# A change to a kernel

A Trainium2 kernel in raw Bass. Each change is traced through the code before it is run; then its result is given, and at the end why.

## The inputs

The reference program's inputs, by name, type and shape:

~~~text
x: float32 [16, 128, 128]
ctx_1024: float32 [16, 128, 128]
L0_xattn_Wq: float32 [16, 128, 64]
L0_xattn_Wk: float32 [16, 128, 64]
L0_xattn_Wv: float32 [16, 128, 64]
L0_xattn_Wo: float32 [1024, 128]
L0_ffn_w_gate: float32 [352, 128]
L0_ffn_w_up: float32 [352, 128]
L0_ffn_w_down: float32 [128, 352]
L1_xattn_Wq: float32 [128, 1024]
L1_xattn_Wk: float32 [128, 1024]
L1_xattn_Wv: float32 [128, 1024]
L1_xattn_Wk_ip: float32 [128, 1024]
L1_xattn_Wv_ip: float32 [128, 1024]
L1_xattn_Wo: float32 [1024, 128]
L1_xattn_bo: float32 [128]
L1_ffn_rw1: float32 [128, 512]
L1_ffn_rb1: float32 [512]
L1_ffn_rw2: float32 [512, 8]
L1_ffn_rb2: float32 [8]
L1_ffn_w1: float32 [8, 128, 512]
L1_ffn_b1: float32 [8, 512]
L1_ffn_w2: float32 [8, 512, 128]
L1_ffn_b2: float32 [8, 128]
~~~

## The kernel

This version passes the check below. Parts that the changes do not touch are left out, as marked.

~~~python
import math
from contextlib import ExitStack
import concourse.bass as bass
from concourse import mybir
ALU = mybir.AluOpType
ACT = mybir.ActivationFunctionType
AX_X = mybir.AxisListType.X
F32 = mybir.dt.float32
F32R = mybir.dt.float32r
I32 = mybir.dt.int32
U32 = mybir.dt.uint32
P = 128
B, S, D = 16, 128, 128
H, HD = 16, 64
INNER = H * HD
PAIR = 2
GROUPS = B // PAIR
HB = 4
BLOCKS = H // HB
STEPS = BLOCKS * 2
TILES = HB * HD // P
TEXT = 77
# ... lines 23 to 25 left out
E, HID, TOPK = 8, 512, 2
KT_HID = HID // P
QUAD = 4
QUADS = B // QUAD
# ... lines 30 to 41 left out
NT = TOPK * B * S // P + E - 1
PARTS = [(0, PAIR), (PAIR, PAIR), (QUAD, QUAD), (2 * QUAD, QUAD), (3 * QUAD, QUAD)]
UNITS = [(0, QUAD), (QUAD, QUAD), (2 * QUAD, QUAD), (3 * QUAD, PAIR), (3 * QUAD + PAIR, PAIR)]
EARLY_U = 3
EARLY_ROWS = TOPK * UNITS[EARLY_U][0] * S
NT_EARLY = -((E * (P - 1) - EARLY_ROWS) // P)
SPARE = E - 1
RW_GROUPS = GROUPS // 2
ROW = D + 1
# ... lines 51 to 56 stand in the diff
    keep = ExitStack()
    def sem(name):
        return keep.enter_context(nc.semaphore(name))
# ... lines 60 to 63 left out
    with keep:
        x_sb = sbuf("x_sb", [P, B, D])
# ... lines 66 to 107 left out
        xn_sb = [sbuf(f"xn_sb{i}", [P, QUAD, D], F32, mem) for i in range(2)]
# ... lines 109 to 114 left out
        ysum = sbuf("ysum", [P, B, TOPK, D])
# ... lines 116 to 157 left out
        gate_p = sbuf("gate_p", [P, 4, B])
# ... lines 159 to 184 left out
        scores = [sbuf(f"scores{i}", [P, HB, S], F32, mem) for i in range(4)]
# ... lines 186 to 190 left out
        neg_max = sbuf("neg_max", [P, 4, 2, HB], F32, mem)
        sums = sbuf("sums", [P, 4, 2, HB], F32, mem)
# ... lines 193 to 195 left out
        ps_scores = psum_banks(["ps_s0", "ps_s1"], mem)
# ... lines 197 to 208 left out
        py = psum_banks(["py0", "py1"], mem)
# ... lines 210 to 237 left out
        s_y = [sem(f"y_loaded{q}") for q in range(QUADS)]
        class Chain:
# ... lines 240 to 246 left out
            def link(self, ins):
                ins.then_inc(self.sem, 1)
                self.n = self.n + 1
                self.eng.wait_ge(self.sem, self.n)
        def wait_pos(eng, s, n):
            if not isinstance(n, int) or n > 0:
                eng.wait_ge(s, n)
# ... lines 254 to 260 stand in the diff
               "v_ready", "q_copied", "k_copied", "v_copied", "ctx_staged", "max_ready", "sum_ready",
               "w_quant", "wT_ready", "w_hi", "w_lo", "centerA", "msA", "rstdA", "xq", "tA", "hiA", "loA", "gate",
               "tanh", "gate_read", "up", "h", "hq", "hT", "hT_copied", "down", "x_ffn", "centerC", "msC", "rstdC", "xnC",
               "tC", "hiC", "loC", "centerD", "msD", "rstdD", "xnD", "tD", "hiD", "loD")}
        NG = 2 * GROUPS
        SEGS = [[(0, S)], [(0, TEXT), (TEXT, S)]]
# ... lines 267 to 275 left out
        FFN_FROM, FFN_TO = 2 * STEPS, (NG - 1) * STEPS - 4
        D_AT = [(81, 83, 84, 85), (91, 93, 94, 95), (101, 103, 104, 105), (106, 107, 108, 109), (111, 112, 113, 114),
                (116, 117, 118, 119), (124, 125, 126, 127), (NG * STEPS + 4,)]
        BIAS_AT = 98
        ROUTE_FROM = (114, 117, 120, NG * STEPS)
        LIST_AT = ROUTE_FROM[EARLY_U - 1] + 4
        TAIL = NG * STEPS + 2
        def d_at(N):
            for d, at in enumerate(D_AT):
                if N in at:
                    return {"s": 4 + at.index(N), "d": d}
            return {"s": None, "d": None}
        def routes(N):
            return [(u, N - at) for u, at in enumerate(ROUTE_FROM) if 0 <= N - at <= 4]
# ... lines 290 to 299 left out
        def trunk(eng, step):
            def at(G, s):
                N = G * STEPS + s
                step(G, G % GROUPS, s, G // GROUPS, 1 if G > GROUPS else 0, first=G == 0, last=G == NG - 1,
                     nxt=1 if G >= GROUPS - 1 else 0, f=ffn_at(N), fd=d_at(N))
            for N in range(TAIL):
                G = min(N // STEPS, NG - 1)
                at(G, N - G * STEPS)
            return lambda N: at(NG - 1, N - (NG - 1) * STEPS)
# ... lines 309 to 332 left out
        def quad(q):
            return slice(q * QUAD, (q + 1) * QUAD)
# ... lines 335 to 368 left out
        def part_high(act, p):
            act.wait_ge(s_ctxp, p + 1)
            nc.scalar.activation(ctx_view(ctxT_hi, p), ctx_psum(p), ACT.Copy).then_inc(s_ctx_hi, 1)
            act.wait_ge(NS["xnT"], p + 1)
            nc.scalar.activation(xnT_hi[:, span(p), :], xn_psum(p), ACT.Copy).then_inc(NS["hi"], 1)
        def w0_high(act, j):
            i, cols = w0_half(j)
            act.wait_ge(s_w0[j], 16)
            nc.scalar.activation(l0_hi[:, i, cols], w_raw[i][:, cols], ACT.Copy).then_inc(s_split0_hi, 1)
# ... lines 378 to 385 left out
        def statistics(dve, p):
            b0, nb = PARTS[p]
            dve.wait_ge(s_x[p], 16)
            for b in range(b0, b0 + nb):
                ins = nc.vector.bn_stats(stats[:, b, :], x_sb[:, b, :])
            ins.then_inc(norm_chain, 1)
            dve.wait_ge(norm_chain, 2 * p + 1)
            for b in range(b0, b0 + nb):
                ins = nc.vector.bn_aggr(mean_var[:, b, :], stats[:, b, :])
            ins.then_inc(norm_chain, 1)
            dve.wait_ge(norm_chain, 2 * p + 2)
            nc.vector.tensor_scalar(rstd[:, span(p)], mean_var[:, span(p), 1], EPS, None,
                                    ALU.add).then_inc(NS["stats"], 1)
        def normalise(dve, p):
            b0, nb = PARTS[p]
            dve.wait_ge(NS["rstd"], p + 1)
            for b in range(b0, b0 + nb):
                ins = nc.vector.tensor_scalar(xn_sb[p % 2][:, b - b0, :], x_sb[:, b, :], mean_var[:, b, 0:1],
# ... lines 404 to 417 left out
        def setup_vector(dve):
            statistics(dve, 0)
            normalise(dve, 0)
            w0_low(dve, 0)
            part_low(dve, 0)
# ... lines 423 to 428 stand in the diff
            b0, nb = PARTS[p]
            wait_pos(pool, NS["xnT"], p - 1)
            nc.gpsimd.tensor_tensor(xn_sb[p % 2][:, 0:nb, :], x_sb[:, span(p), :],
                                    over_width(mean_var[:, span(p), 0], nb), ALU.subtract).then_inc(NS["centred"], 1)
        def scale_part(pool, p):
            b0, nb = PARTS[p]
            pool.wait_ge(NS["rstd"], p + 1)
            pool.wait_ge(NS["centred"], p)
            nc.gpsimd.tensor_tensor(xn_sb[p % 2][:, 0:nb, :], xn_sb[p % 2][:, 0:nb, :],
                                    over_width(rstd[:, span(p)], nb), ALU.mult).then_inc(NS["xn"], 1)
        def rstd_part(pool, p):
            pool.wait_ge(NS["stats"], p + 1)
            nc.gpsimd.tensor_tensor(rstd[:, span(p)], rstd[:, span(p)], minus_half[:, span(p)],
                                    ALU.pow).then_inc(NS["rstd"], 1)
        def weights_transpose(pe, N):
            if N in WT_AT[:2]:
                i = WT_AT.index(N)
                pe.wait_ge(SS["w_quant"], i + 1)
                pe.wait_ge(s_ctx_lo if i else NS["lo"], len(PARTS))
                for t, (r0, rn) in enumerate(FT):
                    ins = nc.tensor.transpose(pf[i][:, r0:r0 + rn], fw_raw[0:rn, i, t, :], ident[0:rn, 0:rn])
                ins.then_inc(SS["wT_ready"], 1)
            if N == WT_AT[2]:
                pe.wait_ge(SS["w_quant"], 3)
                pe.wait_ge(SS["w_lo"], 1)
                for t, (r0, rn) in enumerate(FT):
                    ins = nc.tensor.transpose(pf[0][0:rn, t * P:(t + 1) * P], dw_raw[:, r0:r0 + rn], ident[:, :])
                ins.then_inc(SS["wT_ready"], 1)
        def weights_high(act, N):
            if N in WT_AT[:2]:
                i = WT_AT.index(N)
                act.wait_ge(SS["wT_ready"], i + 1)
                nc.scalar.activation(guT_hi[:, i, :], pf[i][:, 0:FF], ACT.Copy).then_inc(SS["w_hi"], 1)
            if N == WT_AT[2]:
                act.wait_ge(SS["wT_ready"], 3)
                for t, (r0, rn) in enumerate(FT):
                    ins = nc.scalar.activation(dnT[0:rn, t, :], pf[0][0:rn, t * P:(t + 1) * P], ACT.Copy)
                ins.then_inc(SS["w_hi"], 1)
        def weights_low(dve, N):
            if N in WT_LOW:
                i = WT_LOW.index(N)
# ... lines 470 to 472 left out
        def trunk_tensor(pe):
# ... lines 474 to 619 left out
            def ranks(u, with_totals):
# ... lines 621 to 635 left out
                if with_totals:
                    pe.wait_ge(MS["counted"], u + 1)
                    ins = nc.tensor.matmul(pf[1][:, QUAD * E:(QUAD + 1) * E], ones_pp[:, :], counts[:, u, :],
# ... lines 639 to 668 left out
            def step(G, g, s, lay, prev, first=False, last=False, nxt=None, f=None, fd=None):
# ... lines 670 to 673 left out
                if s < STEPS:
                    hb, par = s // 2, s % 2
                    m = G * BLOCKS + hb
                    if par == 0:
                        pe.wait_ge(SS["q_copied"], m + 1)
                        pe.wait_ge(SS["k_copied"], k_upto(m + 1))
                    if par == 0:
                        l2 = prev if s < 2 else lay
# ... lines 682 to 688 stand in the diff
                                for half in range(2):
                                    rows = slice(HD * half, HD * half + HD)
                                    ins = nc.tensor.matmul(ps_scores[half][:, j * S:(j + 1) * S],
                                                           QT[hb % 2][rows, t, bb, :], k_home(m)[rows, t, bb, :],
                                                           start=True, stop=True)
                                    if j == HB - 1:
# ... lines 695 to 697 left out
                if s < STEPS:
                    if par == 1:
                        project_v(m, G, hb, lay, last and hb == BLOCKS - 1)
                    elif hb + 1 < BLOCKS:
                        project_q(m + 1, g, hb + 1, lay)
                        project_k(m + 1, g, hb + 1, lay)
                    elif not last:
# ... lines 705 to 718 left out
                if (s >= 2 or not first) and s - 2 < STEPS:
                    pe.wait_ge(SS["probs_ready"], n - 1)
# ... lines 721 to 725 left out
                    for j in range(HB):
# ... lines 727 to 730 left out
                if s % 2 == 0 and (s >= 4 or not first) and s < STEPS + 4:
# ... lines 732 to 736 left out
                    for bb in range(PAIR):
                        for t in range(TILES):
                            for par in range(2):
                                i = t * 2 + par
                                ins = nc.tensor.matmul(
                                    ps_heads[par * HD:(par + 1) * HD, (bb * TILES + t) * S:(bb * TILES + t + 1) * S],
# ... lines 743 to 772 left out
        def trunk_scalar(act):
            def copy_q(m, hb):
                act.wait_ge(SS["q_ready"], m + 1)
                nc.scalar.activation(QT[hb % 2][:, :, :, :].rearrange("p t b s -> p (t b s)"),
                                     q_bank(m)[:, :], ACT.Copy,
                                     scale=float(HD) ** -0.5).then_inc(SS["q_copied"], 1)
            def copy_k(m, hb):
                if m < GROUPS * BLOCKS:
                    act.wait_ge(SS["k_ready"], m + 1)
                    nc.scalar.activation(KT[hb % 2][:, :, :, :],
                                         k_bank(m, 0)[:, :].rearrange("p (t s b) -> p t b s", t=TILES, b=PAIR),
                                         ACT.Copy).then_inc(SS["k_copied"], 1)
# ... lines 785 to 794 left out
            def mean_square(g, which, src, name):
                act.wait_ge(SS["center" + name], g + 1)
                wait_pos(act, SS["rstd" + name], 2 * g - 1)
                for b in range(PAIR):
                    ins = nc.scalar.activation(fsq[:, b, :], src[:, b, :], ACT.Square, scale=float(D) ** -0.5,
                                               accum_out=fms[:, which, b:b + 1])
                ins.then_inc(SS["ms" + name], 1)
            def high(g, bank, name):
                act.wait_ge(SS["t" + name], g + 1)
                nc.scalar.activation(xnT_hi[:, bass.ds(g * PAIR, PAIR), :],
                                     bank[:, 0:PAIR * S].rearrange("p (b s) -> p b s", b=PAIR),
                                     ACT.Copy).then_inc(SS["hi" + name], 1)
# ... lines 807 to 811 left out
            def slot(s, n, a, c):
                if s == 0 and a is not None:
                    act.wait_ge(SS["tA"], a + 1)
                    wait_pos(act, SS["up"], a)
                    nc.scalar.activation(fqT_hi[:, :, :].rearrange("p b s -> p (b s)"), pf[0][:, 0:PAIR * S],
                                         ACT.Copy).then_inc(SS["hiA"], 1)
                if s == 2 and c is not None:
                    for b in range(PAIR):
# ... lines 820 to 824 left out
                        nc.scalar.activation(hqT[0:FT[2][1], b, 2, :], pf[b][0:FT[2][1], 2 * S:3 * S],
                                             ACT.Copy).then_inc(SS["hT_copied"], 1)
                if s == 4 and a is not None:
                    act.wait_ge(SS["gate"], a + 1)
                    wait_pos(act, SS["h"], a)
                    for b in range(PAIR):
                        ins = nc.scalar.activation(silu_h[:, b, :], pf[b][:, 0:FF], ACT.Tanh, scale=0.5)
# ... lines 832 to 834 left out
            def router_half(u, k):
# ... lines 836 to 838 left out
                nc.scalar.activation(hidT[k][:, :, :].rearrange("p b s -> p (b s)"), pf[0][:, :], ACT.Identity,
                                     bias=rbT[:, 1, k:k + 1], scale=0.5).then_inc(MS["r_half"], 1)
# ... lines 841 to 844 left out
            def router_silu(u, k):
# ... lines 846 to 849 left out
                nc.scalar.activation(hidT[k][:, 0:nb, :].rearrange("p b s -> p (b s)"), pf[k % 2][:, 0:nb * S], ACT.Silu,
                                     bias=rbT[:, 0, k:k + 1]).then_inc(MS["r_silu"], 1)
# ... lines 852 to 865 left out
            def copy_heads(s, G, first):
                if (s >= 4 or not first) and s < STEPS + 4:
# ... lines 868 to 870 left out
                    nc.scalar.activation(headsT[:, :, :, :].rearrange("p b t s -> p (b t s)"),
                                         ps_heads[:, :], ACT.Copy).then_inc(SS["heads_copied"], 1)
            def copy_probs(n, s, G, first):
                if (s >= 2 or not first) and s - 2 < STEPS:
                    act.wait_ge(SS["pT_ready"], n - 1)
                    wait_pos(act, SS["heads_ready"], G * BLOCKS + (s - 6) // 2 + 1)
                    nc.scalar.activation(probsT[(s - 2) % 4][:, :, :].rearrange("p h s -> p (h s)"),
                                         ps_pT[:, :], ACT.Copy).then_inc(SS["pT_copied"], 1)
# ... lines 879 to 884 stand in the diff
                    if par == 0 and (hb + 1 < BLOCKS or not last):
                        copy_q(m + 1, (hb + 1) % BLOCKS)
                early_slot(**f)
                if fd["s"] == 6:
                    mean_square(fd["d"], 2, fz, "D")
# ... lines 890 to 896 stand in the diff
                    if par == 1:
                        act.wait_ge(SS["v_ready"], m + 1)
                        wait_pos(act, SS["heads_ready"], m - 1)
                        nc.scalar.activation(V[hb % 2][:, :, :].rearrange("p b d -> p (b d)"),
                                             v_bank(m)[:, :], ACT.Copy).then_inc(SS["v_copied"], 1)
                    if lay == 0:
                        act.wait_ge(SS["max_ready"], n + 1)
                        for j in range(HB):
# ... lines 905 to 912 stand in the diff
                for p, t in parts_at(n):
                    if t == 3:
                        part_high(act, p)
# ... lines 916 to 922 stand in the diff
                if fd["s"] == 7:
                    high(fd["d"], ps_pT, "D")
# ... lines 925 to 935 left out
        def trunk_vector(dve):
            chain = Chain(dve, "t_chain")
            def update_x(mr, g):
# ... lines 939 to 942 left out
                xs = x_sb[:, bass.ds(g * PAIR, PAIR), :]
                nc.vector.tensor_tensor(xs, ps_heads[:, 0:PAIR * D].rearrange("p (b d) -> p b d", b=PAIR), xs,
                                        ALU.add).then_inc(SS["x_updated"], 1)
            def over_keys(v, width):
                return v.rearrange("p (h a) -> p h a", a=1).broadcast_to([P, HB, width])
# ... lines 948 to 1009 left out
            def center(which, dst, xs, name):
                chain.need()
                nc.vector.scalar_tensor_tensor(out=dst[:, :, :], in0=bc_d(fmean[:, which, :]), scalar=-1.0 / D,
                                               in1=xs, op0=ALU.mult, op1=ALU.add).then_inc(SS["center" + name], 1)
# ... lines 1014 to 1028 left out
            def x_plus(c):
                if c is not None:
                    dve.wait_ge(SS["down"], c + 1)
                    nc.vector.tensor_tensor(x_of(c), pf[1][:, 0:PAIR * D].rearrange("p (b d) -> p b d", b=PAIR),
                                            x_of(c), ALU.add).then_inc(SS["x_ffn"], 1)
            def slot(s, part, n=None, a=None, c=None, d=None):
# ... lines 1035 to 1103 left out
                if a is not None:
                    if at == (4, 3):
                        dve.wait_ge(SS["tanh"], a + 1)
                        for b in range(PAIR):
                            ins = nc.vector.scalar_tensor_tensor(out=silu_h[:, b, :], in0=silu_h[:, b, :], scalar=1.0,
                                                                 in1=pf[b][:, 0:FF], op0=ALU.add, op1=ALU.mult)
# ... lines 1110 to 1125 left out
            def bank_of(par):
                return ps_scores[par][:, :].rearrange("p (h s) -> p h s", h=HB)
            def masked_scores(n, s):
                dve.wait_ge(SS["scores_ready"], n + 1)
                wait_pos(dve, SS["probs_ready"], n - 3)
                nc.vector.tensor_tensor(scores[s % 4][:, :, :], bank_of(s % 2),
                                        causal[:, :].rearrange("p (a s) -> p a s", a=1).broadcast_to([P, HB, S]),
                                        ALU.add).then_inc(SS["masked"], 1)
            def row_max(s, src, lay):
                for i, (k0, k1) in enumerate(SEGS[lay]):
                    ins = nc.vector.tensor_reduce(neg_max[:, s % 4, i, :], src[:, :, k0:k1], AX_X, ALU.max,
# ... lines 1137 to 1153 stand in the diff
                wait_pos(dve, SS["probs_ready"], n - 3)
                dve.wait_ge(SS["max_ready"], n + 1)
                for i, (k0, k1) in enumerate(SEGS[1]):
                    ins = nc.vector.tensor_tensor(scores[s % 4][:, :, k0:k1], bank_of(s % 2)[:, :, k0:k1],
                                                  over_keys(neg_max[:, s % 4, i, :], k1 - k0), ALU.add)
                ins.then_inc(SS["shifted"], 1)
            def step(G, g, s, lay, prev, first=False, last=False, nxt=None, f=None, fd=None):
                n = G * STEPS + s
                def part(i):
                    if i == 0:
                        weights_low(dve, n)
                    if i in (2, 3) and QUANT_FROM <= n < QUANT_TO:
                        now = [k for k in range(21) if QUANT_FROM + k * (QUANT_TO - QUANT_FROM) // 21 == n]
# ... lines 1167 to 1179 stand in the diff
                p4, before = (s - 1) % 4, prev if s == 0 else lay
                has_sums = (s >= 1 or not first) and s - 1 < STEPS
                if has_sums and s % 2 == 0:
                    exp_sums(n, p4, before)
# ... lines 1184 to 1188 left out
                if s < STEPS and s % 2 == 0:
                    if lay == 0:
                        masked_scores(n, s)
                        if has_sums:
                            invert_sums(n, p4, before)
                        masked_scores(n + 1, s + 1)
                        for par in range(2):
                            dve.wait_ge(SS["masked"], n + par + 1)
                            row_max(s + par, scores[(s + par) % 4][:, :, :], lay)
                    else:
                        dve.wait_ge(SS["scores_ready"], n + 1)
                        row_max(s, bank_of(0), lay)
                        if has_sums:
# ... lines 1202 to 1209 stand in the diff
                part(1)
                for u, t in routes(n):
                    route(u, t)
                if n == LIST_AT:
                    early_list()
                if has_sums and (s % 2 == 1 or s >= STEPS):
                    invert_sums(n, p4, before)
# ... lines 1217 to 1232 left out
            def router_product(q, k):
                dve.wait_ge(MS["r_tanh"], q * KT_HID + k + 1)
                nc.vector.scalar_tensor_tensor(out=hidT[k][:, :, :], in0=r_tanh[k % 2][:, :, :], scalar=1.0,
                                               in1=hidT[k][:, :, :], op0=ALU.add, op1=ALU.mult).then_inc(MS["r_silu"], 1)
            def choose(u):
                b0, nb = UNITS[u]
                if u == 0:
                    dve.wait_ge(MS["const"], 3)
                    chain.link(nc.vector.tensor_tensor(
# ... lines 1242 to 1245 left out
                chain.link(nc.vector.tensor_tensor(
                    logits[:, bs, :], pf[1][:, 0:nb * E].rearrange("p (b e) -> p b e", b=nb),
                    rb2_bc[:, :].rearrange("p (a e) -> p a e", a=1).broadcast_to([P, nb, E]), ALU.add))
                for b in range(b0, b0 + nb):
                    ins = nc.vector.max(top_val[:, b, :], logits[:, b, :])
                chain.link(ins)
                for b in range(b0, b0 + nb):
                    ins = nc.vector.max_index(top_idx[:, b, :], top_val[:, b, :], logits[:, b, :])
                chain.link(ins)
                chain.link(nc.vector.tensor_copy(idx_f[:, bs, :], top_idx[:, bs, 0:TOPK]))
                chain.link(nc.vector.tensor_tensor(
                    pick[:, 0:nb, :, :], idx_f[:, bs, :].rearrange("p b (j a) -> p b j a", a=1)
                    .broadcast_to([P, nb, TOPK, E]),
                    iota_e[:, :].rearrange("p (a c e) -> p a c e", a=1, c=1).broadcast_to([P, nb, TOPK, E]),
                    ALU.is_equal))
                wait_pos(dve, MS["rank"], u)
                nc.vector.tensor_tensor(chosen[:, 0:nb, :], pick[:, 0:nb, 0, :], pick[:, 0:nb, 1, :],
                                        ALU.add).then_inc(MS["chosen"], 1)
                dve.wait_ge(MS["chosen"], u + 1)
                by_e = chosen[:, 0:nb, :].rearrange("p b e -> p e b")
                if u > 0:
                    chain.link(nc.vector.tensor_reduce(tiles_e[:, :], by_e, AX_X, ALU.add))
                    dve.wait_ge(MS["counted"], u)
                    nc.vector.tensor_tensor(counts[:, u, :], counts[:, u - 1, :], tiles_e[:, :],
                                            ALU.add).then_inc(MS["counted"], 1)
                else:
                    nc.vector.tensor_reduce(counts[:, 0, :], by_e, AX_X, ALU.add).then_inc(MS["counted"], 1)
# ... lines 1273 to 1296 left out
            def finish_list(i0, n, cum, step_e, first_of):
# ... lines 1298 to 1302 left out
                nc.vector.scalar_tensor_tensor(out=tile_row[:, at], in0=tile_f[:, 0, at], scalar=float(REGION),
                                               in1=tile_f[:, 2, at], op0=ALU.mult, op1=ALU.add).then_inc(MS["list"], 1)
# ... lines 1305 to 1336 left out
        def trunk_gpsimd(pool):
            def stage(G, g, lay):
                if lay == 0:
                    pool.wait_ge(s_ctx_lo, part_of(g) + 1)
                for i, (k0, k1) in enumerate(SEGS[lay]):
                    for st, src in ((st_hi, ctxT_hi), (st_lo, ctxT_lo)):
                        ins = nc.gpsimd.tensor_copy(st[i][:, :, k0:k1],
                                                    src[:, bass.ds(g, 1), k0:k1, :].rearrange("p g s b -> p (g b) s"))
                ins.then_inc(SS["ctx_staged"], 1)
            def rstd_of(g, which, name):
                pool.wait_ge(SS["ms" + name], g + 1)
                nc.gpsimd.tensor_tensor(frstd[:, which, :], fms[:, which, :], eps_sb[:, :],
                                        ALU.add).then_inc(SS["rstd" + name], 1)
# ... lines 1350 to 1357 left out
            def step(G, g, s, lay, prev, first=False, last=False, nxt=None, f=None, fd=None):
# ... lines 1359 to 1361 left out
                if fd["s"] == 6 and n < ROUTE_FROM[0]:
                    rstd_of(fd["d"], 2, "D")
                if (s >= 1 or not first) and s - 1 < STEPS:
# ... lines 1365 to 1367 left out
                    for i, (k0, k1) in enumerate(SEGS[prev if s == 0 else lay]):
                        ins = nc.gpsimd.tensor_tensor(probs[(s - 1) % 2][:, :, k0:k1], scores[r][:, :, k0:k1],
                                                      rsums[:, r, i, :].rearrange("p (h a) -> p h a", a=1)
                                                      .broadcast_to([P, HB, k1 - k0]), ALU.mult)
                    ins.then_inc(SS["probs_ready"], 1)
                if fd["s"] == 6 and n >= ROUTE_FROM[0]:
# ... lines 1374 to 1389 left out
                if splits and s == s_low:
                    cols = bass.ds(g * per, per)
                    pool.wait_ge(split, 2 * g + 1)
# ... lines 1393 to 1402 stand in the diff
                blank(n - GROUPS * STEPS)
                if n >= ROUTE_FROM[0]:
                    dispatch_constants(n - ROUTE_FROM[0])
                if n in TWIN_AT:
                    twin(TWIN_AT.index(n))
                for u in range(EARLY_U):
                    if n in SEND_AT[u]:
                        for i in SEND_AT[u][n]:
                            send(u, i // TOPK, i % TOPK)
# ... lines 1412 to 1418 left out
            def add_bias(g):
# ... lines 1420 to 1422 left out
                xg = x_sb[:, g * PAIR:(g + 1) * PAIR, :]
                nc.gpsimd.tensor_tensor(xg, xg, bo_bc[:, :].rearrange("p (a d) -> p a d", a=1)
                                        .broadcast_to([P, PAIR, D]), ALU.add).then_inc(SS["x_biased"], 1)
            def clear_ids(e):
                nc.gpsimd.iota(xs[1][:, :, D].bitcast(I32), pattern=[[P, B]], base=TOPK * REGION + e * REGION,
                               channel_multiplier=1).then_inc(s_blank, 1)
            def blank(t):
# ... lines 1430 to 1436 left out
                if t == STEPS + 2 * (E + 1) + 2:
                    pool.wait_ge(s_slots, 16 * (E + 1))
                    for j in range(TOPK):
                        ins = nc.gpsimd.iota(xs[j][:, :, D].bitcast(I32), pattern=[[TOPK, B]], base=j,
                                             channel_multiplier=TOPK * B)
# ... lines 1442 to 1469 left out
            TWIN_AT = (110, 113, 119, 127)
            SEND_AT = [{118: range(0, 3), 119: range(3, 6), 120: range(6, 8)},
# ... lines 1472 to 1479 stand in the diff
            nb = E * KT_HID + KT_HID
            pe.wait_ge(s_small, 16 * 6)
            nc.tensor.transpose(ps_pT[:, 0:nb], bias_rows[:, :], ident[0:nb, 0:nb]).then_inc(MS["bias"], 1)
        def bias_copy(act):
            act.wait_ge(MS["bias"], 1)
            act.wait_ge(SS["x_updated"], GROUPS * BLOCKS)
            nc.scalar.activation(w1b[:, :, HID:W1_COLS], ps_pT[:, 0:E * KT_HID].rearrange("p (e k) -> p e k", e=E),
                                 ACT.Copy)
            nc.scalar.activation(rbT[:, 0, :], ps_pT[:, E * KT_HID:E * KT_HID + KT_HID], ACT.Copy)
            nc.scalar.activation(rbT[:, 1, :], ps_pT[:, E * KT_HID:E * KT_HID + KT_HID], ACT.Copy,
                                 scale=0.5).then_inc(MS["bias_copied"], 1)
        def moe_tensor(pe, pieces):
# ... lines 1492 to 1507 left out
            def turn(i):
                if i < 2:
                    pe.wait_ge(SS["v_copied"], NG * BLOCKS)
                if i == 2:
                    pe.wait_ge(SS["x_updated"], NG * BLOCKS)
                pe.wait_ge(s_xt[i % RING], 16 * (i // RING + 1))
                wait_pos(pe, MS["xT"], i - 1)
                nc.tensor.transpose(px_of(i)[:, 0:S], xt[i % RING][:, 0:D], ident[:, :]).then_inc(MS["x_up"], 1)
            def up(i):
                pe.wait_ge(MS["xT"], i + 1)
                pe.wait_ge(MS["w1s"], i + 1)
                if i == 0:
                    pe.wait_ge(SS["shifted"], GROUPS * STEPS)
                for k in range(KT_HID):
                    if k % 2 == 0:
                        wait_pos(pe, MS["h"], (i - 1) * KT_HID + k + 2)
                    ins = nc.tensor.matmul(ph[k // 2][:, (k % 2) * P:(k % 2 + 1) * P],
                                           w1s[i % 3][:, 0, k * P:(k + 1) * P], xT[i % 2][:, :], start=True, stop=True)
                    if k % 2 == 1:
                        ins.then_inc(MS["eh"], 1)
            def down(i):
                pe.wait_ge(MS["w2s"], i + 1)
                wait_pos(pe, MS["y_out"], i - 1)
# ... lines 1531 to 1547 left out
        def moe_scalar(act, pieces):
# ... lines 1549 to 1558 left out
            def turned(i):
# ... lines 1560 to 1562 left out
                nc.scalar.activation(xT[i % 2][:, :], bank[:, 0:S], ACT.Copy).then_inc(MS["xT"], 1)
# ... lines 1564 to 1567 left out
            for i in range(NT):
# ... lines 1569 to 1572 left out
                for k in range(KT_HID):
                    if k % 2 == 0:
                        act.wait_ge(MS["eh"], 2 * i + k // 2 + 1)
# ... lines 1576 to 1581 stand in the diff
            def scatter(i):
                pool.wait_ge(MS["y_out"], i + 1)
                nc.gpsimd.indirect_dma_start(
# ... lines 1585 to 1588 left out
            for j in range(TOPK):
                send(U - 1, 0, j)
            rstd_of(GROUPS - 1, 2, "D")
            for j in range(TOPK):
                send(U - 1, 1, j)
            twin(U)
            for i in range(NT):
                if 9 <= i < 9 + PAIR * TOPK:
                    send(U, (i - 9) // TOPK, (i - 9) % TOPK)
                scatter(i)
                if i == 17:
                    pool.wait_ge(MS["dif"], 1)
                    nc.gpsimd.tensor_tensor(gate_p[:, 1, :], euler[:, :], gate_p[:, 0, :],
                                            ALU.pow).then_inc(MS["exp"], 1)
        def moe_vector(dve, pieces):
# ... lines 1604 to 1606 left out
            def gate_difference():
                nc.vector.tensor_tensor(gate_p[:, 0, :], top_val[:, :, 1], top_val[:, :, 0],
                                        ALU.subtract).then_inc(MS["dif"], 1)
            def gate_values():
                dve.wait_ge(MS["exp"], 1)
                chain.link(nc.vector.tensor_scalar(gate_p[:, 0, :], gate_p[:, 1, :], 1.0, None, ALU.add))
                chain.link(nc.vector.reciprocal(gate_p[:, 2, :], gate_p[:, 0, :]))
                nc.vector.tensor_tensor(gate_p[:, 3, :], gate_p[:, 1, :], gate_p[:, 2, :],
                                        ALU.mult).then_inc(MS["gates"], 1)
# ... lines 1616 to 1620 left out
            def stage_w2(i, e):
                wait_pos(dve, MS["y"], i - 2)
                wait_pos(dve, MS["y_out"], i - 2)
                nc.vector.tensor_copy(w2s[i % 3][:, :, :], w2b[:, bass.ds(e, 1), :]).then_inc(MS["w2s"], 1)
            def y_out(i):
# ... lines 1626 to 1628 left out
                nc.vector.tensor_tensor(ysb[i % YB][:, :], py[i % 2][:, 0:D], w2s[i % 3][:, 0, KT_HID * D:W2_COLS],
                                        ALU.add).then_inc(MS["y_out"], 1)
# ... lines 1631 to 1653 left out
            dve.wait_ge(SS["v_ready"], NG * BLOCKS)
# ... lines 1655 to 1662 left out
            for i in range(NT):
# ... lines 1664 to 1669 left out
                    stage_w2(i + 1, e[i + 1])
                if i > 0:
                    y_out(i - 1)
# ... lines 1673 to 1679 stand in the diff
                        ins = nc.vector.scalar_tensor_tensor(out=x_sb[:, b, :], in0=ysum[:, b, j, :],
                                                             scalar=gate_p[:, 2 + j, b:b + 1], in1=x_sb[:, b, :],
                                                             op0=ALU.mult, op1=ALU.add)
# ... lines 1683 to 1690 stand in the diff
        @block.sync
        def _(sp):
            def load_x(p):
                sp.dma_start(x_sb[:, span(p), :], x[span(p), :, :].rearrange("b s d -> s b d")).then_inc(s_x[p], 16)
# ... lines 1695 to 1702 left out
            load_x(0)
            load_w0(0)
            load_ctx(0)
            load_w0(1)
# ... lines 1707 to 1715 stand in the diff
                sp.dma_start(fw_raw[:, i, 0:2, :],
                             w[0:2 * P, :].rearrange("(t p) n -> p t n", p=P)).then_inc(s_fw[i], 16)
# ... lines 1718 to 1722 left out
            for p in (3, 4):
                load_x(p)
# ... lines 1725 to 1743 left out
            for part in range(2):
                if part == 1:
                    sp.wait_ge(SS["scores_ready"], NG * STEPS)
# ... lines 1747 to 1760 left out
            sp.wait_ge(SS["v_ready"], NG * BLOCKS)
            for i in range(NT):
                if i == NT_EARLY:
                    sp.wait_ge(MS["list"], 2)
                    sp.wait_ge(s_sent_late, 16 * (TOPK * B - EARLY_ROWS // P))
                load_tile(i)
            for i in range(YB):
                sp.wait_ge(s_ysc[i], 16 * ((NT - i + YB - 1) // YB))
            sp.wait_ge(SS["v_ready"], NG * BLOCKS)
            for q in range(QUADS):
# ... lines 1771 to 1779 stand in the diff
            nc.gpsimd.memset(ident[:, :], 0.0).then_inc(s_const, 1)
            nc.gpsimd.memset(fw_raw[:, :, 2, :], 0.0).then_inc(s_fz, 1)
            nc.gpsimd.memset(causal[:, :], 0.0)
# ... lines 1783 to 1793 left out
            rstd_part(pool, 0)
            moe_gpsimd(pool, trunk_gpsimd(pool))
        @block.scalar
        def _(act):
            nc.scalar.preload_act_table(ACT.Exp)
# ... lines 1799 to 1828 left out
~~~

## The check

Each version is built for the chip and then run in the instruction-level simulator with its race detector on. The run must end, and the outputs must be finite and agree with the reference within bounds. A version can fail by a data race, a semaphore race, a deadlock, NaN or inf, wrong values, a read of memory that it has not written, or a refusal by the build. The simulator fills memory that was never written with NaN and refuses most reads of bytes that still belong to an earlier tile.

## Change 1, to the kernel above

~~~diff
--- before.py
+++ after.py
@@ -51,6 +51,8 @@
 YROWS = TOPK * REGION + SLOTS + SPARE * P
 RING = 8
 YB = 6
+DVE_QUADS, ACT_QUADS = (0, 2), (1, 3)
+STORE_ORDER = DVE_QUADS + ACT_QUADS
 def build_program(nc, x, ctx_in, L0_Wq, L0_Wk, L0_Wv, L0_Wo, w_gate, w_up, w_down,
                   L1_Wq, L1_Wk, L1_Wv, L1_Wk_ip, L1_Wv_ip, L1_Wo, L1_bo,
                   rw1, rb1, rw2, rb2, w1, b1, w2, b2, out):
@@ -254,7 +256,7 @@
         MS = {k: sem(f"m_{k}") for k in
               ("tokens", "twins", "const", "rh", "r_half", "r_tanh", "r_silu", "lg", "lg_copied", "top", "dif", "exp", "gates", "bias", "bias_copied",
                "chosen", "counted", "rank", "slots", "list", "x_up", "xT", "w1s", "w2s", "eh", "h", "y",
-               "rows", "y_out", "x_final")}
+               "rows", "y_out", "x_final", "weighed")}
         SS = {k: sem(k) for k in
               ("scores_ready", "masked", "shifted", "exp_ready", "sums_ready", "probs_ready", "pT_ready",
                "pT_copied", "heads_ready", "heads_copied", "out_ready", "x_updated", "x_biased", "q_ready", "k_ready",
@@ -423,6 +425,7 @@
             for j in (1, 2):
                 w0_low(dve, j)
             statistics(dve, 1)
+            statistics(dve, 2)
         def over_width(v, nb):
             return v.rearrange("p (b a) -> p b a", a=1).broadcast_to([P, nb, D])
         def center_part(pool, p):
@@ -682,7 +685,8 @@
                         if l2 == 0:
                             wait_pos(pe, SS["masked"], n)
                         else:
-                            wait_pos(pe, SS["shifted"], g * STEPS + s)
+                            pe.wait_ge(SS["exp_ready"], n - 1)
+                            wait_pos(pe, SS["shifted"], m - GROUPS * BLOCKS)
                         for t in range(TILES):
                             for bb in range(PAIR):
                                 j = t * PAIR + bb
@@ -879,6 +883,7 @@
             def step(G, g, s, lay, prev, first=False, last=False, nxt=None, f=None, fd=None):
                 n = G * STEPS + s
                 heads_first = lay == 0 and HEADS_FROM <= n
+                probs_first = s % 2 == 0 and n < ROUTE_FROM[0]
                 if s < STEPS:
                     hb, par = s // 2, s % 2
                     m = G * BLOCKS + hb
@@ -890,7 +895,7 @@
                 if s < STEPS:
                     if par == 0 and (hb + 1 < BLOCKS or not last):
                         copy_k(m + 1, (hb + 1) % BLOCKS)
-                    if par == 0:
+                    if probs_first:
                         copy_probs(n, s, G, first)
                     if heads_first and par == 0:
                         copy_heads(s, G, first)
@@ -905,8 +910,17 @@
                             ins = nc.scalar.activation(scores[s % 4][:, j, :], scores[s % 4][:, j, :], ACT.Exp,
                                                        bias=neg_max[:, s % 4, 0, j:j + 1],
                                                        accum_out=sums[:, s % 4, 0, j:j + 1])
+                    elif par == 0:
+                        act.wait_ge(SS["max_ready"], n + 1)
+                        act.wait_ge(SS["probs_ready"], n - 3)
+                        for j in range(HB):
+                            for i, (k0, k1) in enumerate(SEGS[1]):
+                                ins = nc.scalar.activation(scores[s % 4][:, j, k0:k1],
+                                                           ps_scores[0][:, j * S + k0:j * S + k1], ACT.Exp,
+                                                           bias=neg_max[:, s % 4, i, j:j + 1],
+                                                           accum_out=sums[:, s % 4, i, j:j + 1])
                     else:
-                        act.wait_ge(SS["shifted"], g * STEPS + s + 1)
+                        act.wait_ge(SS["shifted"], m - GROUPS * BLOCKS + 1)
                         ins = nc.scalar.activation(scores[s % 4][:, :, :], scores[s % 4][:, :, :], ACT.Exp)
                     ins.then_inc(SS["exp_ready"], 1)
                 weights_high(act, n)
@@ -916,7 +930,7 @@
                 slot(**f)
                 for u, t in routes(n):
                     route_mid(u, t)
-                if s % 2 == 1 or s >= STEPS:
+                if not probs_first:
                     copy_probs(n, s, G, first)
                 if s % 2 == 0 and not heads_first:
                     copy_heads(s, G, first)
@@ -1137,17 +1151,17 @@
                                                   negate=True)
                 ins.then_inc(SS["max_ready"], 1)
             def exp_sums(n, p4, lay):
-                if lay == 0:
+                if lay == 0 or p4 % 2 == 0:
                     return
                 dve.wait_ge(SS["exp_ready"], n)
                 for i, (k0, k1) in enumerate(SEGS[lay]):
                     ins = nc.vector.tensor_reduce(sums[:, p4, i, :], scores[p4][:, :, k0:k1], AX_X, ALU.add)
                 ins.then_inc(SS["sum_ready"], 1)
             def invert_sums(n, p4, lay):
-                if lay == 0:
+                if lay == 0 or p4 % 2 == 0:
                     dve.wait_ge(SS["exp_ready"], n)
                 else:
-                    dve.wait_ge(SS["sum_ready"], n - GROUPS * STEPS)
+                    dve.wait_ge(SS["sum_ready"], (n - GROUPS * STEPS) // 2)
                 nc.vector.reciprocal(rsums[:, p4, 0:len(SEGS[lay]), :],
                                      sums[:, p4, 0:len(SEGS[lay]), :]).then_inc(SS["sums_ready"], 1)
             def shifted_scores(n, s):
@@ -1167,13 +1181,13 @@
                         if i - 2 < len(now):
                             quantise_weights(now[i - 2])
                     for p, t in parts_at(n):
-                        if t == 0 and i == 3:
+                        if t == 0 and i == 3 and p > 2:
                             statistics(dve, p)
                         if t == 4 and i == 0:
                             part_low(dve, p)
                     if n == 0 and i in (2, 3):
                         w0_low(dve, i + 1)
-                    if n == 1 and i == 2:
+                    if n == 2 and i == 2:
                         w0_low(dve, 5)
                     slot(part=i, **f)
                     slot(part=i, **fd)
@@ -1202,8 +1216,7 @@
                             invert_sums(n, p4, before)
                         dve.wait_ge(SS["scores_ready"], n + 2)
                         row_max(s + 1, bank_of(1), lay)
-                        for par in range(2):
-                            shifted_scores(n + par, s + par)
+                        shifted_scores(n + 1, s + 1)
                 part(0)
                 if has_sums and s % 2 == 1:
                     exp_sums(n, p4, before)
@@ -1393,10 +1406,10 @@
                     nc.gpsimd.tensor_tensor(lo[:, cols], big_raw[:, cols], hi[:, cols].bitcast(F32),
                                             ALU.subtract).then_inc(split, 1)
                 for p, t in parts_at(n):
-                    if t == 1:
+                    if t == 1 and p > 2:
                         rstd_part(pool, p)
                         center_part(pool, p)
-                    if t == 2:
+                    if t == 2 and p > 2:
                         scale_part(pool, p)
                 if lay == 1 and s == 0:
                     add_bias(g)
@@ -1472,8 +1485,10 @@
                        {121: range(0, 3), 122: range(3, 6), 123: range(6, 8)},
                        {124: range(0, 2), 125: range(2, 4), 126: range(4, 6), 128: range(6, 8)}]
             stage(0, 0, 0)
-            rstd_part(pool, 1)
-            center_part(pool, 1)
+            for p in (1, 2):
+                rstd_part(pool, p)
+                center_part(pool, p)
+                scale_part(pool, p)
             return trunk(pool, step), rstd_of, twin, send
         RH = slice(0, HID)
         def bias_transpose(pe):
@@ -1576,6 +1591,14 @@
                     nc.scalar.activation(hT[i % 2][:, k, :], ph[k // 2][:, (k % 2) * P:(k % 2 + 1) * P],
                                          ACT.Silu, bias=w1s[i % 3][:, 0, HID + k:HID + k + 1]).then_inc(MS["h"], 1)
                 piece(i)
+            act.wait_ge(MS["gates"], 1)
+            for q in ACT_QUADS:
+                act.wait_ge(s_y[q], 16)
+                for j in range(TOPK):
+                    for b in range(q * QUAD, (q + 1) * QUAD):
+                        ins = nc.scalar.activation(ysum[:, b, j, :], ysum[:, b, j, :], ACT.Copy,
+                                                   scale=gate_p[:, 2 + j, b:b + 1])
+                    ins.then_inc(MS["weighed"], 1)
         def moe_gpsimd(pool, pieces):
             tail, rstd_of, twin, send = pieces
             U = len(UNITS) - 1
@@ -1673,7 +1696,7 @@
                 piece(i)
             y_out(NT - 1)
             dve.wait_ge(MS["gates"], 1)
-            for q in range(QUADS):
+            for q in DVE_QUADS:
                 dve.wait_ge(s_y[q], 16)
                 for j in range(TOPK):
                     for b in range(q * QUAD, (q + 1) * QUAD):
@@ -1683,8 +1706,16 @@
                     if j == 0:
                         chain.link(ins)
                 ins.then_inc(MS["x_final"], 1)
+            for i, q in enumerate(ACT_QUADS):
+                for j in range(TOPK):
+                    dve.wait_ge(MS["weighed"], i * TOPK + j + 1)
+                    ins = nc.vector.tensor_tensor(x_sb[:, quad(q), :], x_sb[:, quad(q), :], ysum[:, quad(q), j, :],
+                                                  ALU.add)
+                    if j == 0:
+                        chain.link(ins)
+                ins.then_inc(MS["x_final"], 1)
         def store(sp, q):
-            sp.wait_ge(MS["x_final"], q + 1)
+            sp.wait_ge(MS["x_final"], STORE_ORDER.index(q) + 1)
             sp.dma_start(out.rearrange("b s d -> s b d")[:, bass.ds(q * QUAD, QUAD), :],
                          x_sb[:, bass.ds(q * QUAD, QUAD), :]).then_inc(s_out, 16)
         block = keep.enter_context(nc.Block())
@@ -1707,9 +1738,9 @@
             load_w0(2)
             load_x(1)
             load_ctx(1)
+            load_x(2)
             for j in (3, 4, 5):
                 load_w0(j)
-            load_x(2)
             load_ctx(2)
             sp.wait_ge(s_fz, 1)
             for i, w in enumerate((w_gate, w_up)):
@@ -1771,9 +1802,8 @@
                 sp.dma_start(ysum[:, quad(q), :, :],
                              y_dram[0:TOPK * REGION, :].rearrange("(p b j) d -> p b j d", p=P, j=TOPK)[:, quad(q), :, :])\
                     .then_inc(s_y[q], 16)
-            for q in range(QUADS - 1):
+            for q in STORE_ORDER:
                 store(sp, q)
-            store(sp, QUADS - 1)
             sp.wait_ge(s_out, 16 * QUADS)
         @block.gpsimd
         def _(pool):
~~~

### Trace

1. Hunks in order.
   - Constants `DVE_QUADS`, `ACT_QUADS`, `STORE_ORDER` and semaphore `weighed`.
   - `setup_vector` adds `statistics(dve, 2)`.
   - PE scores: the layer-1 wait becomes `exp_ready` n-1 plus `shifted` m-GROUPS*BLOCKS.
   - ACT: `probs_first`. Even layer-1 steps take Exp straight from `ps_scores[0]` with bias `neg_max` and `accum_out` in `sums`. Odd steps wait `shifted` m-32+1.
   - DVE: `exp_sums` and `invert_sums` skip even slots, and `sum_ready` is halved. Statistics run in the trunk only for p > 2. `w0_low(5)` moves to n == 2. `shifted_scores` is called once per pair.
   - Pool: parts 1 and 2 are finished in setup.
   - Tail: ACT scales `ysum` of quads 1 and 3, DVE adds them, the stores are reordered, and `load_x(2)` moves earlier.

2. Sizes: GROUPS = 8, BLOCKS = 4, STEPS = 8, NG = 16. Layer 1 is n = 64 to 127, m = 32 to 63.

3. Is PSUM bank 0 overwritten while ACT reads it? At n = 66, s = 2, PE waits `exp_ready` 65, so exps 0 to 64 are done, step 64's bank-0 reads among them. Bank 1 of step 65 is covered by `shifted` m-32 = 1. At n = 64, `prev` is 0, so the wait is `masked` 64. At n = 72, `prev` is 1 and m = 36, giving `shifted` 4, the four calls of G = 8. At n = 126, m = 63: `exp_ready` 125 and `shifted` 31. The DVE maximum on bank 0 precedes the exp through `act.wait_ge(SS["max_ready"], n + 1)`. Meanwhile DVE reads bank 1, a different bank.

4. Do the new SBUF accesses on ACT race? `scores[s % 4]` was last read by Pool for step n-4, and `probs_ready` n-3 closes that. Pool formed those probabilities from `rsums`, after the reciprocal had read `sums`, so the `accum_out` write follows as well. `neg_max[:, s % 4]` is next written at n+4, after `scores_ready` n+5. PE gives that only after `exp_ready` n+3, which includes exp n. The operands are legal for ScalarE: PSUM read, SBUF write, [P,1] bias. No race here.

5. Sum counters. At n = 66, p4 = 1: `exp_sums` raises `sum_ready` to 1 and the wait is (66-64)//2 = 1. At n = 72, p4 = 3: 4 against 4. At n = 128: 32 against 32. At n = 64, `before` is 0, so neither call touches it. At odd n, p4 is even: `exp_sums` returns and `invert_sums` waits `exp_ready` n, by which time ACT has written the sums. Consistent.

6. Counter `shifted`. `shifted_scores` ends with one `ins.then_inc(SS["shifted"], 1)` after its segment loop. Before the change it was called for par 0 and 1 at each even layer-1 step: 8 groups * 4 blocks * 2 = 64. The old ACT wait `g * STEPS + s + 1` peaks at 7*8+7+1 = 64, which agrees. Now it is called once per pair: 8*4 = 32. The ACT wait `m - GROUPS * BLOCKS + 1` peaks at 63-32+1 = 32, and the PE wait at 31. Both can be met.

7. Does another wait still use the old count? In `moe_tensor`, outside every hunk, `up` has `if i == 0:` then `pe.wait_ge(SS["shifted"], GROUPS * STEPS)`. That asks for 64. The final value is 32, since step 6's old count of exactly 64 leaves no room for a further producer and the new ACT waits count one per pair. PE must issue `up(0)` for the first expert tile, and stops there for ever.

8. What follows from that stop? `MS["eh"]` is raised only by the matmuls behind that wait, so ACT stops at `act.wait_ge(MS["eh"], 2 * i + k // 2 + 1)` for i = 0. `MS["h"]`, then `y` and `y_out`, never advance, so Pool's `scatter(0)` waits at `pool.wait_ge(MS["y_out"], i + 1)`. SP's wait on `s_ysc` is never met. Nothing on another queue raises `shifted`, as DVE's trunk has ended.

9. Is anything earlier fatal? Setup: DVE runs statistics 0, 1, 2, so the `norm_chain` waits 2p+1 and 2p+2 stay in order. `load_x(2)` has no wait of its own among the printed lines. Pool `center_part(2)` waits `xnT` 1, part 0's transpose, before reusing `xn_sb[0]`. `scale_part(1)` waits `rstd` 2 and `centred` 1, and part 2 waits 3 and 2. PE's setup lines are left out.

10. `w0_low(5)` at n = 2 comes after DVE's `masked_scores(2)`, which needs PE's scores of step 2. If `project_v(0)` at n = 1 needed half 5, that would be a cycle. The lines of `w0_half` and `project_v` are left out, so this stays open; it too would be a hang.

11. `copy_probs` after the exp from n = 114 on even steps: the exp needs `max_ready` n+1 and `probs_ready` n-3, neither printed as depending on the copy of step n-2's probabilities. At s >= STEPS, n >= 128, so the copy still happens once.

12. Tail: ACT waits `gates` 1 and `s_y[q]` 16 and raises `weighed` four times; DVE waits 1 to 4 and links the two adds. `x_final` order is quads 0, 2, 1, 3, and `STORE_ORDER.index(q) + 1` gives 1, 2, 3, 4. Correct, but never reached.

13. Weighing: the attention rewrite is ordered as far as printed and gives no race before the expert phase. The certain fault on every schedule is PE's wait for `shifted` 64 with only 32 increments. The forecast is a hang at the first expert up-projection.

Verdict before the run: it deadlocks (chance of passing: 2 in 100).

### Result

The version deadlocked.

~~~text
DeadlockException: Deadlock detected!
simulate(): machine quiescent with 28 timeline(s) still parked — deadlock:
  core 0 I-12326: parked on SemWait { wait: SyncWait { sync_type: semaphore, id: 240, ant_name: Some("rstdD"), wait_mode: sem_ge_imm, wait_value: Some(16), wait_reg: None }, receive_overhead_ns: 7 }
  core 0 I-13557: parked on SemWait { wait: SyncWait { sync_type: semaphore, id: 147, ant_name: Some("tile_scattered0"), wait_mode: sem_ge_imm, wait_value: Some(16), wait_reg: None }, receive_overhead_ns: 0 }
  core 0 I-1670: parked on SemWait { wait: SyncWait { sync_type: semaphore, id: 239, ant_name: Some("msD"), wait_mode: sem_ge_imm, wait_value: Some(8), wait_reg: None }, receive_overhead_ns: 35 }
  core 0 I-3978: parked on SemWait { wait: SyncWait { sync_type: semaphore, id: 181, ant_name: Some("m_eh"), wait_mode: sem_ge_imm, wait_value: Some(1), wait_reg: None }, receive_overhead_ns: 8 }
[cut]
~~~

## Trying a fix

Step 7 found it: `up(0)` asks `shifted` for 64 of 32. ACT's `m_eh` wait for 1 sits behind it; `msD` 8 is Pool in `rstd_of`, ahead of `scatter(0)`. The wait must now also cover ACT's bank-0 reads, through `exp_ready`.

~~~diff
--- before.py
+++ after.py
@@ -1533,5 +1533,6 @@
                 pe.wait_ge(MS["w1s"], i + 1)
                 if i == 0:
-                    pe.wait_ge(SS["shifted"], GROUPS * STEPS)
+                    pe.wait_ge(SS["exp_ready"], NG * STEPS)
+                    pe.wait_ge(SS["shifted"], GROUPS * BLOCKS)
                 for k in range(KT_HID):
                     if k % 2 == 0:
~~~

Both counts can be reached: 128 steps raise `exp_ready` once each, and 8 * 4 = 32 calls raise `shifted`. Together they order the last ACT read of bank 0 and the last DVE read of bank 1 before `up(0)`. Neither producer needs the expert matmuls. The run had reached this phase, so `w0_low(5)` made no cycle. What remains is a tail fault that the stop hid, in the new `weighed` path or the store order. Chance of passing: 88 in 100.

The patched version passed the check.

The run confirms that `up(0)` can be passed and that the new tail holds; the patched version was not run on a chip. The patch cures the fault. "Must now also cover" is too strong: in the trunk PE waits for `probs_ready` 128 at n = 129, which likely already orders every exp. That `ph` uses the score banks is a guess at left-out lines. The hidden tail fault the forecast allowed for did not appear.

## Why change 1 failed

The deciding rule comes from the code: a wait for at least a count can end only if its semaphore's increments reach that count. Before the change one `shifted_scores` per layer-1 step made exactly the number that `GROUPS * STEPS` asks for. Since the wait stood outside the hunks, it kept the old total. A chip would hang too, since nothing else raises `shifted`.

The trace in hindsight. The forecast before the run was right, by the real cause. Steps 6 and 7 decided it.

Step 1 is false in saying that `invert_sums` skips even slots: only `exp_sums` returns there, while `invert_sums` still takes the reciprocal, after a wait on `exp_ready`, as step 5 has it.

Step 8 is false in "so Pool's `scatter(0)` waits": `rstd_of(GROUPS - 1, 2, "D")` stands before that loop, and its wait is not met, so Pool stops there first. Its SP wait on `s_ysc` stands: it is reached and never met, the printed `tile_scattered0` 16.

Step 10's doubt rested on left-out lines. The patched version keeps `w0_low(dve, 5)` at n == 2 and passes, so it is no deadlock. The orderings of steps 3, 4, 9, 11 and 12 also stand unchanged in the patched version.

To carry over. When a change alters how often a semaphore is raised, as here from once per step to once per pair, search every wait on it, also in later phases outside the diff, and compare each constant with the new total. Check as well which reads the old count covered and the new one does not.
